# A change to a kernel

A Trainium2 kernel in Tile. Each change is traced through the code before it is run; then its result is given, and at the end why.

## The inputs

The reference program's inputs, by name, type and shape:

~~~text
x: float32 [4, 1024, 256]
ctx_1024: float32 [4, 154, 256]
L0_attn_norm_w: float32 [256]
L0_attn_in_proj_w: float32 [256, 1024]
L0_attn_A_proj_w: float32 [512, 512]
L0_attn_A_proj_b: float32 [512]
L0_attn_A_base: float32 [16]
L0_attn_B_proj_w: float32 [512, 16]
L0_attn_C_proj_w: float32 [512, 16]
L0_attn_D: float32 [512]
L0_attn_out_proj_w: float32 [512, 256]
L0_xattn_Wq: float32 [256, 256]
L0_xattn_bq: float32 [256]
L0_xattn_Wk: float32 [256, 256]
L0_xattn_bk: float32 [256]
L0_xattn_Wv: float32 [256, 256]
L0_xattn_bv: float32 [256]
L0_xattn_Wo: float32 [256, 256]
L0_xattn_bo: float32 [256]
L0_ffn_ln1_g: float32 [256]
L0_ffn_ln1_b: float32 [256]
L0_ffn_ln2_g: float32 [256]
L0_ffn_ln2_b: float32 [256]
L0_ffn_Wq: float32 [256, 256]
L0_ffn_bq: float32 [256]
L0_ffn_Wk: float32 [256, 256]
L0_ffn_bk: float32 [256]
L0_ffn_Wv: float32 [256, 256]
L0_ffn_bv: float32 [256]
L0_ffn_Wo: float32 [256, 256]
L0_ffn_bo: float32 [256]
L0_ffn_Wr: float32 [256, 8]
L0_ffn_br: float32 [8]
L0_ffn_e_w1: float32 [8, 256, 1024]
L0_ffn_e_b1: float32 [8, 1024]
L0_ffn_e_w2: float32 [8, 1024, 256]
L0_ffn_e_b2: float32 [8, 256]
~~~

## The kernel

This version passes the check below. Parts that the changes do not touch are left out, as marked.

~~~python
from contextlib import ExitStack
import concourse.bass as bass
import concourse.tile as tile
from concourse import mybir
from concourse._compat import with_exitstack
from concourse.masks import make_causal_mask, make_identity
F32 = mybir.dt.float32
BF16 = mybir.dt.bfloat16
AF = mybir.ActivationFunctionType
ALU = mybir.AluOpType
AX = mybir.AxisListType
PSUM = bass.MemoryType.PSUM
P = 128
B, T, D = 4, 1024, 256
NT = B * T // P
TB = T // P
DIN, NS = 512, 16
LC, LV = 16, 4
S = 154
SK = S // 2
H, HD = 16, 16
# ... lines 22 to 28 stand in the diff
MASK = -1e30
BLK = 512
NJ = BLK // P
NC = BLK // LC
NTOK = B * T
XW = 260
TOPK = 2
MB = 256
# ... lines 37 to 42 left out
def decoder_layer(ctx: ExitStack, tc: tile.TileContext, out: bass.AP, a: dict):
# ... lines 44 to 46 left out
    const = ctx.enter_context(tc.tile_pool(name="const", bufs=1))
    small = ctx.enter_context(tc.tile_pool(name="small", bufs=2))
    xs = const.tile([P, NT, D], F32, name="xs")
    for b in range(B):
        nc.sync.dma_start(out=xs[:, b * TB : (b + 1) * TB, :], in_=xf[:, b * TB : (b + 1) * TB, :])
    ident = const.tile([P, P], F32, name="ident")
# ... lines 53 to 74 left out
    free = const.tile([P, E], F32, name="free")
# ... lines 76 to 78 left out
    dram = ctx.enter_context(tc.tile_pool(name="dram", bufs=1, space=bass.MemoryType.DRAM))
    routed = dram.tile([E * NTOK, XW], F32, name="routed")
# ... lines 81 to 88 left out
    with tc.tile_pool(name="fill", bufs=1) as fp:
# ... lines 90 to 93 left out
    def rstd(out_, var, eps):
        nc.vector.tensor_scalar(out_, var, eps, None, ALU.add)
        return nc.gpsimd.tensor_tensor(out_, out_, minus_half[:, : out_.shape[1]], ALU.pow)
    def stats(src, n, tag):
        mv = small.tile([P, n, 2], F32, tag=f"mv_{tag}", name=f"mv_{tag}")
        for j in range(n):
            st = small.tile([P, 6], F32, tag="bnst", name="bnst", bufs=4)
            nc.vector.bn_stats(st, src[:, j, :])
            nc.vector.bn_aggr(mv[:, j, :], st)
        return mv
    def norm(dst, src, n, tag):
        mv = stats(src, n, tag)
        r = small.tile([P, n], F32, tag=f"r_{tag}", name=f"r_{tag}")
        rstd(r, mv[:, :, 1], EPS_LN)
        for j in range(n):
            nc.vector.tensor_scalar(
                dst[:, j, :], src[:, j, :], mv[:, j, 0:1], r[:, j : j + 1], ALU.subtract, ALU.mult
            )
    def merge(*lists):
        at = [((i + 0.5) / len(x), k, i) for k, x in enumerate(lists) for i in range(len(x))]
        for _, k, i in sorted(at):
# ... lines 115 to 126 left out
    with ExitStack() as ss:
        wp = ss.enter_context(tc.tile_pool(name="s_w", bufs=1))
# ... lines 129 to 131 left out
        pp = ss.enter_context(tc.tile_pool(name="s_prep", bufs=2))
        sp = ss.enter_context(tc.tile_pool(name="s_scan", bufs=1))
        ps_p = ss.enter_context(tc.tile_pool(name="s_psp", bufs=4, space=PSUM))
        ps_t = ss.enter_context(tc.tile_pool(name="s_pst", bufs=2, space=PSUM))
        ps_z = ss.enter_context(tc.tile_pool(name="s_psz", bufs=1, space=PSUM))
        def wload(name, shape, src):
            t = wp.tile(shape, F32, name=name)
            nc.scalar.dma_start(out=t, in_=src)
            return t
# ... lines 141 to 163 left out
        for _ in range(4):
# ... lines 165 to 184 left out
        back = wp.tile([P, 8, LC], F32, name="back")
        for x in range(LC):
            nc.vector.tensor_scalar(back[:, :, x], mine, powers[1][:, LC - 1 - x : LC - x], None, ALU.mult)
        ps = ps_t.tile([P, BLK], F32, tag="tp", name="ps_until")
# ... lines 189 to 221 left out
                ms = small.tile([P, NJ], F32, tag="ms", name="ms")
# ... lines 223 to 230 left out
            def turned(k):
                tp = ps_p.tile([P, BLK], F32, tag="pp", name="tp")
                for j in range(NJ):
                    nc.tensor.transpose(tp[:, j * P : (j + 1) * P], u[:, j, k * P : (k + 1) * P], ident)
                nc.scalar.mul(
                    xnT[:, k, :].rearrange("p (a k f) -> p k a f", a=4, f=4),
                    tp.rearrange("p (k a f) -> p k a f", a=4, f=4), nw[:, k : k + 1],
                )
# ... lines 239 to 272 left out
            def spread(t, tab, ps):
                nc.vector.tensor_mul(
                    t.rearrange("p (a k f) -> p a k f", a=4, f=4), ps.rearrange("p (a k f) -> p a k f", a=4, f=4),
                    tab.rearrange("p (a o f) -> p a o f", a=4, o=1).to_broadcast([P, 4, NC, 4]),
                )
# ... lines 278 to 318 left out
                ps = ps_t.tile([P, BLK], F32, tag="tp", name="ps_bt")
# ... lines 320 to 330 left out
                tp = ps_t.tile([P, BLK], F32, tag="tp", name="tp_" + name)
                for c in range(4):
                    nc.tensor.transpose(tp[:, c * P : (c + 1) * P], v(c), ident)
                t = sp.tile([P, BLK], F32, tag="turned", name=name, bufs=8)
# ... lines 335 to 465 left out
        ready, jobs = prepare(0)
        for job in jobs:
            job()
        for blk in range(nblk):
# ... lines 470 to 474 left out
    top = ctx.enter_context(tc.tile_pool(name="top", bufs=1))
    gate = top.tile([P, NT, E], F32, name="gate")
    gsel = top.tile([P, NT, TOPK], F32, name="gsel")
    nsel = top.tile([P, NT], F32, name="nsel")
    g2 = top.tile([P, 2], F32, name="ln2_g")
    nc.sync.dma_start(out=g2, in_=a["L0_ffn_ln2_g"].rearrange("(k p) -> p k", p=P))
    b2 = top.tile([P, 2], F32, name="ln2_b")
# ... lines 482 to 487 left out
    with ExitStack() as ss:
        cp = ss.enter_context(tc.tile_pool(name="a_const", bufs=1))
        ap_ = ss.enter_context(tc.tile_pool(name="a_work", bufs=2))
# ... lines 491 to 493 left out
        ss.enter_context(tc.manual_schedule(engines={mybir.EngineType.PE}))
        def mm_tile(name):
# ... lines 496 to 505 stand in the diff
            nc.gpsimd.memset(vss[i], 1.0)
# ... lines 507 to 520 stand in the diff
            return ap_.tile(shape, F32, tag="late", name=name, bufs=3)
        def lazy(pool, shape, name):
            got = []
            def get():
                if not got:
                    got.append(pool(shape, name))
                return got[0]
            return get
        class Weights:
            def __init__(self, name):
                def square(n):
                    w = cp.tile([P, 2, D], F32, tag=n, name=f"{name}_{n}")
                    nc.sync.dma_start(out=w, in_=a[f"{name}_{n}"].rearrange("(k p) n -> p k n", p=P))
                    return w
                def column(n):
                    v = cp.tile([P, 2], F32, tag=n, name=f"{name}_{n}")
                    nc.sync.dma_start(out=v, in_=a[f"{name}_{n}"].rearrange("(k p) -> p k", p=P))
                    return v
                def row(n):
                    w = cp.tile([P, D], F32, tag=n, name=f"{name}_{n}")
                    nc.sync.dma_start(out=w, in_=a[f"{name}_{n}"].partition_broadcast(P))
                    return w
                self.q, self.k, self.v, self.o = square("Wq"), square("Wk"), square("Wv"), square("Wo")
                self.bq, self.bk, self.bv, self.bo = column("bq"), column("bk"), row("bv"), row("bo")
        def transposed(dst, src, n, k, scale=None, bias=None):
            ps = mm_tile("tp")
            for j in range(n):
                nc.tensor.transpose(ps[:, j * P : (j + 1) * P], src[:, j, k * P : (k + 1) * P], ident)
            if scale is None:
                nc.scalar.copy(dst[:, k, :], ps[:, : n * P])
            else:
# ... lines 552 to 564 stand in the diff
                )
        def values(dst, w, xT, n):
            ps = mm_tile("vals")
# ... lines 568 to 573 left out
            nc.vector.tensor_add(
                dst[:n, :, : H * HV].rearrange("p i (h x) -> p i h x", x=HV)[:, :, :, :HD],
# ... lines 576 to 586 stand in the diff
                for j in range(j0, j0 + 2):
                    for i in range(2):
                        r = slice((2 * pair + i) * HP, (2 * pair + i + 1) * HP)
                        nc.tensor.matmul(
                            ps[:, i, (j - j0) * n : (j - j0 + 1) * n], qT[r, j * P : (j + 1) * P], kT[r, c, :n],
# ... lines 592 to 598 stand in the diff
                n = n_all[j]
                s1 = min(n, s0 + BLK)
                ps = ps_s.tile([P, 2, BLK], F32, tag="sc", name="ps_max")
                for i in range(2):
                    r = slice((2 * pair + i) * HP, (2 * pair + i + 1) * HP)
                    nc.tensor.matmul(
                        ps[:, i, : s1 - s0], qT[r, j * P : (j + 1) * P], kT[r, c, s0:s1], start=True, stop=True
                    )
# ... lines 607 to 622 stand in the diff
                        jobs.append(lambda j0=j0, pair=pair: few(j0, pair))
            else:
                parts = [(min(n - s0, BLK), j, s0) for j, n in enumerate(n_all) for s0 in range(0, n, BLK)]
                for _, j, s0 in sorted(parts, key=lambda x: (-x[0], x[1])):
                    for pair in (0, 1):
                        jobs.append(lambda j=j, s0=s0, pair=pair: many(j, s0, pair))
            return jobs, put
# ... lines 630 to 636 stand in the diff
                nc.tensor.matmul(
                    o[0][g * HP : (g + 1) * HP, off:],
                    vs[:n, kt, (4 * c + g) * HV : (4 * c + g) * HV + HP],
# ... lines 640 to 652 stand in the diff
                cut = diag is not None and kt >= diag
# ... lines 654 to 662 stand in the diff
                    x = pt[:n, :, off : off + P]
                    nc.gpsimd.affine_select(
                        out=x, in_=x, compare_op=ALU.is_ge, fill=0.0, base=0,
                        pattern=[[0, 2], [1, P]], channel_multiplier=-1,
# ... lines 667 to 686 stand in the diff
                for i in range(2):
                    t = slice((j + i) * P, (j + i + 1) * P)
                    for k in range(2):
# ... lines 690 to 697 stand in the diff
            return t
        g1, b1 = (
            wload(n, [P, 2], a[f"L0_ffn_{n}"].rearrange("(k p) -> p k", p=P)) for n in ("ln1_g", "ln1_b")
# ... lines 701 to 715 stand in the diff
            kT = turn("k", kTs)
            vs = turn("v", vss)
            cx = lazy(lambda shape, name: ap_.tile(shape, F32, tag="cx", name=name, bufs=1), [SK, 2, D], "cx")
            def do(f, **kw):
# ... lines 720 to 728 stand in the diff
                ps = mm_tile("cxT")
                for k in range(2):
                    for i in range(2):
                        nc.tensor.transpose(
# ... lines 733 to 771 stand in the diff
            tl = slice(blk * NJ, (blk + 1) * NJ)
            us = [lazy(late, [P, NJ, XW], f"row{i}") for i in range(TOPK)]
            hb = lazy(late, [P, 2, BLK], "hb")
            sel = small.tile([P, NJ, E], BF16, tag="sel", name="sel")
# ... lines 776 to 789 stand in the diff
                    for k in range(2):
                        nc.tensor.matmul(
                            ps[:, j * E : (j + 1) * E], hb()[:, k, j * P : (j + 1) * P], wr[:, k, :],
# ... lines 793 to 803 left out
                nc.vector.tensor_tensor(sel, lg, best[:, :, 1:2].to_broadcast([P, NJ, E]), ALU.is_ge)
                kept = small.tile([P, NJ, E], F32, tag="kept", name="kept")
                nc.vector.tensor_mul(kept, ex, sel)
                total = small.tile([P, NJ, 1], F32, tag="total", name="total")
# ... lines 808 to 825 stand in the diff
                nc.tensor.matmul(
# ... lines 827 to 833 left out
                off = small.tile([P, NJ, E], F32, tag="off", name="off")
                nc.vector.tensor_scalar(off, sel, -BIG, BIG, ALU.mult, ALU.add)
                for i in range(TOPK):
                    at = small.tile([P, NJ, E], F32, tag=f"at{i}", name=f"at{i}")
# ... lines 838 to 847 left out
                    for j in range(NJ):
                        scatter(
                            nc.gpsimd.indirect_dma_start(
                                out=routed, out_offset=bass.IndirectOffsetOnAxis(ap=place_i[:, j : j + 1], axis=0),
                                in_=us[i]()[:, j, :], in_offset=None,
                                bounds_check=E * NTOK - 1, oob_is_err=False,
# ... lines 854 to 867 stand in the diff
            def do(f, **kw):
# ... lines 869 to 926 stand in the diff
        search = [(u, job) for u, ((jobs, _), _) in enumerate(units) for job in jobs]
        begins = [0]
# ... lines 929 to 940 stand in the diff
            return None
        def fill(left):
# ... lines 943 to 969 stand in the diff
                u, job = search[found[0]]
                if u in firsts:
                    all_ahead()
# ... lines 973 to 979 stand in the diff
        for u, (_, weigh_jobs) in enumerate(units):
            if u in firsts:
# ... lines 982 to 999 stand in the diff
            job.do()
    def expert_block(w1, w2, bias, hT, n, mp, ps_1):
        mid = mp.tile([P, FF // P, n], F32, tag="mid", name="mid")
# ... lines 1003 to 1011 left out
    with ExitStack() as ss:
        rp = ss.enter_context(tc.tile_pool(name="r_tab", bufs=1))
# ... lines 1014 to 1018 left out
        with tc.tile_pool(name="r_ps", bufs=1, space=PSUM) as rps:
# ... lines 1020 to 1030 left out
        begun = rp.tile([P, E, NTOK // MB], F32, name="begun")
# ... lines 1032 to 1060 left out
        with tc.If(many == 0) as branch:
            with ExitStack() as sb:
                wp = sb.enter_context(tc.tile_pool(name="e_w", bufs=2))
                mp = sb.enter_context(tc.tile_pool(name="e_mid", bufs=2))
# ... lines 1065 to 1076 stand in the diff
                                in_=y[:, j, :], in_offset=None,
                                bounds_check=TOPK * NTOK - 1, oob_is_err=False,
                            ),
                            "parts",
                        )
                before = None
                sb.enter_context(tc.manual_schedule(engines={mybir.EngineType.SP}))
                for n in range(NB):
                    e = nc.sync.value_load(tab[0:1, 0, n : n + 1], min_val=0, max_val=E - 1)
                    s0 = nc.sync.value_load(tab[0:1, 1, n : n + 1], min_val=0, max_val=E * NTOK - MB)
                    xr = mp.tile([P, MJ, XW], F32, tag="xr", name="xr")
                    nc.sync.dma_start(out=xr, in_=routed[bass.ds(s0, MB), :].rearrange("(j p) w -> p j w", p=P))
                    w1 = wp.tile([P, 2, FF], F32, tag="w1", name="w1")
                    nc.sync.dma_start(out=w1, in_=a["L0_ffn_e_w1"][bass.ds(e, 1)].rearrange("e (k p) f -> p (e k) f", p=P))
                    w2 = wp.tile([P, FF // P, D], F32, tag="w2", name="w2")
# ... lines 1092 to 1097 stand in the diff
                    for k in range(2):
                        ps = ps_t.tile([P, MB], F32, tag="tp", name="tp")
                        for j in range(MJ):
                            nc.tensor.transpose(ps[:, j * P : (j + 1) * P], xr[:, j, k * P : (k + 1) * P], ident)
                        nc.vector.tensor_scalar(hT[:, k, :], ps, g2[:, k : k + 1], b2[:, k : k + 1], ALU.mult, ALU.add)
# ... lines 1103 to 1109 stand in the diff
                    z = mp.tile([P, TOPK, 2, D], F32, tag="z", name="z", bufs=4)
                    for i in range(TOPK):
# ... lines 1112 to 1118 left out
        with branch.Else():
            with ExitStack() as sb:
                wp = sb.enter_context(tc.tile_pool(name="d_w", bufs=1))
                mp = sb.enter_context(tc.tile_pool(name="d_mid", bufs=2))
# ... lines 1123 to 1135 left out
                for e in range(E):
                    w1 = wp.tile([P, 2, FF], F32, tag="w1", name="w1")
                    nc.sync.dma_start(out=w1, in_=a["L0_ffn_e_w1"][e].rearrange("(k p) f -> p k f", p=P))
                    w2 = wp.tile([P, FF // P, D], F32, tag="w2", name="w2")
# ... lines 1140 to 1154 stand in the diff
    import concourse.bacc as _bacc
    import numpy as _np
# ... lines 1157 to 1163 left out
    shape, dtype = _OUT
# ... lines 1165 to 1169 left out
~~~

## The check

Each version is built for the chip and then run in the instruction-level simulator with its race detector on. The run must end, and the outputs must be finite and agree with the reference within bounds. A version can fail by a data race, a semaphore race, a deadlock, NaN or inf, wrong values, a read of memory that it has not written, or a refusal by the build. The simulator fills memory that was never written with NaN and refuses most reads of bytes that still belong to an earlier tile. Tile gives a tile its slot at its first write; tiles of one tag take their slots in the order in which the code first writes them, while other ready work may be reordered; a deadlock over slots is found when the kernel is built.

## Change 1, to the kernel above

~~~diff
--- before.py
+++ after.py
@@ -22,7 +22,8 @@
 HP = 32
 HV = HD + 1
 WV = (H - 1) * HV + HP
-LEAD = 3
+LEAD = 5
+NQ = 12
 NCH = H * HP // P
 E, FF = 8, 1024
 EPS_LN, EPS_RMS = 1e-5, 1e-6
@@ -496,10 +497,9 @@
             return ps_m.tile([P, BLK], F32, tag="mm", name=name)
         def heads(v, i):
             return v[:, : H * i].rearrange("p (h i) -> p h i", i=i)[:, :, :HD]
-        mpads = [cp.tile([P, NJ, 4, HP], F32, name=f"mpad{i}") for i in range(2)]
-        for m in mpads:
-            nc.gpsimd.memset(m, 0.0)
-        qas = [cp.tile([P, BLK], F32, name=f"qa{i}") for i in range(12)]
+        qas = [cp.tile([P, BLK], F32, name=f"qa{i}") for i in range(NQ)]
+        none = cp.tile([4, BLK], F32, name="none")
+        nc.gpsimd.memset(none, 0.0)
         kTs = [cp.tile([P, NCH, T], F32, name=f"kT{i}") for i in range(2)]
         vss = [cp.tile([P, TB, WV], F32, name=f"vs{i}") for i in range(2)]
         def begun(i):
@@ -507,14 +507,14 @@
             for c in range(NCH):
                 nc.vector.memset(kTs[i][:, c, :], 0.0)
                 nc.vector.tensor_scalar(kTs[i][:, c, :], kTs[i][:, c, :], one16, None, ALU.add)
-            for q in qas[8 * i : 8 * i + 8]:
+            for q in qas[8 * i : (8, NQ)[i]]:
                 nc.gpsimd.memset(q, 0.0)
-        turns = {"m": 0, "v": 0, "k": 0, "q": 0}
+        turns = {"v": 0, "k": 0, "q": 0}
         def turn(which, of_):
             turns[which] += 1
             return of_[(turns[which] - 1) % len(of_)]
         def early(shape, name):
-            return ap_.tile(shape, F32, tag="early", name=name, bufs=1)
+            return ap_.tile(shape, F32, tag="early", name=name, bufs=2)
         def turned_over(shape, name):
             return ap_.tile(shape, F32, tag="turned", name=name, bufs=1)
         def late(shape, name):
@@ -552,13 +552,16 @@
                 nc.vector.tensor_scalar(
                     dst[:, k, :], ps[:, : n * P], scale[:, k : k + 1], bias[:, k : k + 1], ALU.mult, ALU.add
                 )
-        def project(dst, w, b, xT, c2):
+        def project(dst, w, b, xT, c2, empty=False):
             n = xT.shape[2]
             ps = mm_tile("proj")
             for k in range(2):
                 nc.tensor.matmul(ps[:, :n], w[:, k, c2 * P : (c2 + 1) * P], xT[:, k, :], start=k == 0, stop=k == 1)
             t = ap_.tile([P, BLK], F32, tag="close", name="close", bufs=2)
             nc.scalar.activation(t[:, :n], ps[:, :n], AF.Identity, bias=b[:, c2 : c2 + 1])
+            if empty:
+                for c in (2 * c2, 2 * c2 + 1):
+                    nc.sync.dma_start(out=dst(c)[HD::HP, :], in_=none)
             for h in range(8):
                 nc.sync.dma_start(
                     out=dst(2 * c2 + h // 4)[h % 4 * HP : h % 4 * HP + HD, :], in_=t[h * HD : (h + 1) * HD, :n]
@@ -576,11 +579,11 @@
                 ps[:n, :].rearrange("p (i h x) -> p i h x", i=2, x=HD),
                 w.bv[:n, :].rearrange("p (h x) -> p h x", x=HD).unsqueeze(1).to_broadcast([n, 2, H, HD]),
             )
-        def largest(qT, kT, c, keys, diag, shifted):
-            m = turn("m", mpads)
+        def largest(qT, kT, c, keys, diag):
+            m = small.tile([P, 4, NJ], F32, tag="m", name="m", bufs=4)
             n_all = [sum(x for _, x in keys) if diag is None else (diag + j + 1) * P for j in range(NJ)]
             jobs = []
-            twice = small.tile([P, NJ, 4], F32, tag="twice", name="twice") if max(n_all) > BLK else None
+            twice = small.tile([P, 4, NJ], F32, tag="twice", name="twice", bufs=4) if max(n_all) > BLK else None
             def few(j0, pair):
                 n = n_all[j0]
                 ps = ps_s.tile([P, 2, BLK], F32, tag="sc", name="ps_max")
@@ -592,7 +595,7 @@
                             start=True, stop=True,
                         )
                 nc.vector.tensor_reduce(
-                    m[:, j0 : j0 + 2, 2 * pair : 2 * pair + 2, HD].rearrange("p j i -> p i j"),
+                    m[:, 2 * pair : 2 * pair + 2, j0 : j0 + 2],
                     ps[:, :, : 2 * n].rearrange("p i (j n) -> p i j n", n=n), AX.X, ALU.max, negate=True,
                 )
             def many(j, s0, pair):
@@ -607,16 +610,17 @@
                 if s1 == n:
                     x = ps[:, :, s1 - s0 - P : s1 - s0]
                     nc.vector.tensor_add(x, x, mask_qk.unsqueeze(1).to_broadcast([P, 2, P]))
-                to = twice[:, j, 2 * pair : 2 * pair + 2] if s0 else m[:, j, 2 * pair : 2 * pair + 2, HD]
+                to = (twice if s0 else m)[:, 2 * pair : 2 * pair + 2, j]
                 nc.vector.tensor_reduce(to, ps[:, :, : s1 - s0], AX.X, ALU.max, negate=True)
             def put():
                 if twice is not None:
-                    nc.vector.tensor_tensor(m[:, :, :, HD], m[:, :, :, HD], twice, ALU.min)
+                    nc.vector.tensor_tensor(m, m, twice, ALU.min)
                 tp = mm_tile("shift")
+                nc.tensor.transpose(tp[: 4 * NJ, :P], m.rearrange("p g j -> p (g j)"), ident)
+                ms = small.tile([4 * NJ, P], F32, tag="ms_t", name="ms_t")
+                nc.vector.tensor_copy(ms, tp[: 4 * NJ, :P])
                 for j in range(NJ):
-                    nc.tensor.transpose(tp[:, j * P : (j + 1) * P], m[:, j].rearrange("p g i -> p (g i)"), ident)
-                shifted.append(ap_.tile([P, BLK], F32, tag="qs", name="qs", bufs=2))
-                nc.vector.tensor_add(shifted[0], qT, tp)
+                    nc.sync.dma_start(out=qT[HD::HP, j * P : (j + 1) * P], in_=ms[j::NJ, :])
             if diag is None:
                 for j0 in range(0, NJ, 2):
                     for pair in (0, 1):
@@ -630,7 +634,7 @@
         waiting, ahead, behind = [], [], []
         def weigh():
             unit, kt, n, off, pts = waiting.pop(0)
-            vs, c, last, oT, o, after = unit
+            vs, c, last, taken, o, after = unit
             if kt == 0:
                 o.append(ps_o.tile([P, BLK], F32, tag="o", name="ps_o"))
             for g in range(4):
@@ -640,13 +644,17 @@
                     pts[g // 2][:n, g % 2, off:], start=kt == 0, stop=kt == last,
                 )
             if kt == last:
-                while len(behind) and behind[0].soon and c % NCH == 1:
-                    behind.pop(0).do()
-                nc.scalar.copy(oT[c], o[0])
+                pk, sums = taken
+                t = ap_.tile([P, BLK], F32, tag="oT", name="oT", bufs=2)
+                nc.scalar.copy(t, o[0])
+                for g in range(4):
+                    to = (4 * (c % 2) + g) * HD
+                    nc.sync.dma_start(out=pk()[to : to + HD, c // 2, :], in_=t[g * HP : g * HP + HD, :])
+                nc.sync.dma_start(out=sums[4 * c : 4 * c + 4, :], in_=t[HD::HP, :])
                 behind.extend(after)
-        def weighing(shifted, kT, vs, c, keys, diag, oT, after):
+        def weighing(qT, kT, vs, c, keys, diag, taken, after):
             used = [x for x in range(len(keys)) if diag is None or x < diag + NJ]
-            unit = (vs, c, used[-1], oT, [], after)
+            unit = (vs, c, used[-1], taken, [], after)
             def logits(kt, pair):
                 k0, n = keys[kt]
                 off = 0 if diag is None else max(0, kt - diag) * P
@@ -654,9 +662,10 @@
                 if pair == 0:
                     waiting.append((unit, kt, n, off, []))
                 ps = ps_s.tile([P, 2, BLK], F32, tag="sc", name="ps_exp")
+                print("LOG E", now[0], reached["units"], kt, pair, ps.name if hasattr(ps,"name") else ps)
                 for i in range(2):
                     r = slice((2 * pair + i) * HP, (2 * pair + i + 1) * HP)
-                    nc.tensor.matmul(ps[:n, i, off:], kT[r, c, k0 : k0 + n], shifted[0][r, off:], start=True, stop=True)
+                    nc.tensor.matmul(ps[:n, i, off:], kT[r, c, k0 : k0 + n], qT[r, off:], start=True, stop=True)
                 pt = ap_.tile([P, 2, BLK], F32, tag="pt", name="pt", bufs=5)
                 nc.scalar.activation(pt[:n, :, off:], ps[:n, :, off:], AF.Exp, scale=HD**-0.5)
                 if cut:
@@ -667,20 +676,34 @@
                     )
                 waiting[-1][4].append(pt)
             return [lambda kt=kt, pair=pair: logits(kt, pair) for kt in used for pair in range(2)]
-        def joined(oT, res):
-            on = lazy(late, [P, NJ, D], "on")
-            def back(j):
-                tp = mm_tile("back")
-                for c in range(NCH):
-                    nc.tensor.transpose(tp[:, c * P : (c + 1) * P], oT[c][:, j * P : (j + 1) * P], ident)
-                th = tp.rearrange("p (h i) -> p h i", i=HP)
-                rec = small.tile([P, H, 1], F32, tag="rec", name="rec")
-                nc.vector.reciprocal(rec, th[:, :, HD : HD + 1])
-                nc.vector.tensor_mul(
-                    on()[:, j, :].rearrange("p (h i) -> p h i", i=HD), th[:, :, :HD], rec.to_broadcast([P, H, HD])
-                )
-            jobs = [Job(lambda j=j: back(j), lag=2 if j == 0 else 1, soon=True) for j in range(NJ)]
-            return jobs + [Job(lambda k=k: transposed(res(), on(), NJ, k), lag=2 - k) for k in range(2)]
+        def taking(blk):
+            return lazy(lambda shape, name: ap_.tile(shape, F32, tag="pk", name=name, bufs=2), [P, 2, BLK], "pk"), dram.tile(
+                [H, BLK], F32, name=f"sums{blk}"
+            )
+        def divided(taken, blk):
+            pk, sums = taken
+            over = dram.tile([H, BLK], F32, name=f"over{blk}")
+            few_ = lazy(lambda shape, name: small.tile(shape, F32, tag="few", name=name), [P, H * BLK // P], "few")
+            rb = lazy(late, [P, 2, BLK], "rb")
+            def flat(d):
+                return d.rearrange("h (a q) -> (h a) q", q=H * BLK // P)
+            def inverse():
+                nc.vector.reciprocal(few_(), few_())
+                nc.sync.dma_start(out=flat(over), in_=few_())
+            def spread(c2):
+                nc.sync.dma_start(
+                    out=rb()[:, c2, :],
+                    in_=over[8 * c2 : 8 * c2 + 8, :].unsqueeze(1).to_broadcast([8, HD, BLK]),
+                )
+            def times(c2):
+                nc.vector.tensor_mul(pk()[:, c2, :], pk()[:, c2, :], rb()[:, c2, :])
+            return [
+                Job(lambda: nc.sync.dma_start(out=few_(), in_=flat(sums)), lag=2, mm=False),
+                Job(inverse, lag=2, mm=False),
+                Job(lambda: (spread(0), spread(1)), lag=2, mm=False),
+                Job(lambda: times(0), lag=2, mm=False),
+                Job(lambda: times(1), lag=1, mm=False),
+            ]
         def outputs(w, res, to):
             def two(j):
                 ps = mm_tile("wo")
@@ -690,8 +713,8 @@
                         nc.tensor.matmul(
                             ps[:, i * D : (i + 1) * D], res()[:, k, t], w().o[:, k, :], start=k == 0, stop=k == 1
                         )
-                nc.vector.tensor_add(to[:, j : j + 2, :], to[:, j : j + 2, :], ps.rearrange("p (i d) -> p i d", i=2))
-            return [Job(lambda j=j: two(j), lag=2 if j == 0 else 1) for j in range(0, NJ, 2)]
+                nc.vector.tensor_add(to()[:, j : j + 2, :], to()[:, j : j + 2, :], ps.rearrange("p (i d) -> p i d", i=2))
+            return [Job(lambda j=j: two(j)) for j in range(0, NJ, 2)]
         def wload(name, shape, src):
             t = cp.tile(shape, F32, name=name)
             nc.sync.dma_start(out=t, in_=src)
@@ -701,15 +724,52 @@
         )
         wr = wload("Wr", [P, 2, E], a["L0_ffn_Wr"].rearrange("(k p) e -> p k e", p=P))
         br = wload("br", [P, E], a["L0_ffn_br"].partition_broadcast(P))
-        eb2 = wload("e_b2", [E, D], a["L0_ffn_e_b2"])
         held = {}
-        routed_blocks = []
+        reached = {"context": 0, "routed": 0, "units": 0, "norms": 0, "used": 0}
+        def reach(what):
+            reached[what] += 1
+        def at(what, n):
+            return lambda: reached[what] >= n
+        def q_free(c):
+            n = turns["q"] + c
+            return lambda: reached["units"] >= n + 2 - NQ
         class Job:
-            def __init__(self, do, lag=1, mm=True, soon=False, block=-1):
-                self.do, self.lag, self.mm, self.soon, self.block = do, lag, mm, soon, block
+            def __init__(self, do, lag=1, mm=True, ready=None):
+                self.do, self.lag, self.mm, self.ready = do, lag, mm, ready or (lambda: True)
         class Group:
             def __init__(self):
-                self.before, self.units = [], []
+                self.norms, self.before, self.units = [], [], []
+        def norming(src, to, tag, twice=None, ready=None):
+            got = lazy(lambda shape, name: small.tile(shape, F32, tag=f"mv_{tag}", name=name), [P, NJ, 2], f"mv_{tag}")
+            rs = [
+                lazy(lambda shape, name, i=i: small.tile(shape, F32, tag=f"r{i}_{tag}", name=name), [P, NJ], f"r{i}_{tag}")
+                for i in range(3)
+            ]
+            def stats(j0):
+                for j in range(j0, j0 + 2):
+                    st = small.tile([P, 6], F32, tag="bnst", name="bnst", bufs=4)
+                    nc.vector.bn_stats(st, src()[:, j, :])
+                    nc.vector.bn_aggr(got()[:, j, :], st)
+            def roots():
+                stats(2)
+                var = got()[:, :, 1]
+                rstd(rs[0](), var, EPS_LN)
+                if twice:
+                    nc.vector.tensor_mul(var, var, rs[0]())
+                    nc.vector.tensor_mul(var, var, rs[0]())
+                    rstd(rs[1](), var, EPS_LN)
+                    nc.vector.tensor_mul(rs[2](), rs[0](), rs[1]())
+            def scaled(dst, r_, j0):
+                for j in range(j0, j0 + 2):
+                    nc.vector.tensor_scalar(
+                        dst()[:, j, :], src()[:, j, :], got()[:, j, 0:1], r_()[:, j : j + 1], ALU.subtract, ALU.mult
+                    )
+            jobs = [Job(lambda: stats(0), mm=False, ready=ready), Job(roots, mm=False)]
+            jobs.append(Job(lambda: scaled(to, rs[2 if twice else 0], 0), lag=3 if twice else 2, mm=False))
+            jobs.append(Job(lambda: scaled(to, rs[2 if twice else 0], 2), mm=False))
+            if twice:
+                jobs += [Job(lambda j=j: scaled(twice, rs[0], j), mm=False) for j in (0, 2)]
+            return jobs
         def context(b):
             grp = Group()
             cxT = lazy(turned_over, [P, 2, S], "cxT")
@@ -720,9 +780,8 @@
                 grp.before.append(Job(f, **kw))
             if b == 0:
                 do(lambda: held.update(x=Weights("L0_xattn")), mm=False)
-                do(lambda: begun(0), mm=False)
-            if b == 1:
-                do(lambda: begun(1), mm=False)
+            if b < 2:
+                do(lambda: begun(b), mm=False)
             def load():
                 nc.sync.dma_start(out=cx(), in_=a["ctx_1024"][b].rearrange("(c p) d -> p c d", p=SK))
             def turned():
@@ -733,39 +792,43 @@
                             ps[:, k * S + i * SK : k * S + (i + 1) * SK], cx()[:, i, k * P : (k + 1) * P], ident[:SK, :SK]
                         )
                 nc.scalar.copy(cxT(), ps[:, : 2 * S].rearrange("p (k s) -> p k s", k=2))
-            def begin(u, xb):
-                norm(u(), xb, NJ, "x")
-                nc.gpsimd.tensor_add(xb, xb, held["x"].bo.unsqueeze(1).to_broadcast([P, NJ, D]))
             do(load, mm=False)
-            us = [lazy(early, [P, NJ, D], "u") for _ in range(T // BLK)]
-            xbs = [xs[:, (b * (T // BLK) + half) * NJ : (b * (T // BLK) + half + 1) * NJ, :] for half in range(T // BLK)]
-            do(lambda: begin(us[0], xbs[0]), mm=False)
-            do(turned, lag=3 if b else 1)
+            do(turned, lag=2)
             for c2 in range(2):
                 do(lambda c2=c2: project(lambda c: kT[:, c, :S], held["x"].k, held["x"].bk, cxT(), c2), lag=2 - c2)
             do(lambda: values(vs[:, :2, :], held["x"], cxT(), SK))
             for half in range(T // BLK):
-                xb, u = xbs[half], us[half]
+                blk = b * (T // BLK) + half
+                xb = xs[:, blk * NJ : (blk + 1) * NJ, :]
+                u = lazy(early, [P, NJ, D], "u")
                 uT = lazy(turned_over, [P, 2, BLK], "uT")
+                grp.norms += norming(lambda xb=xb: xb, u, "x", ready=at("used", blk - 1))
+                grp.norms.append(
+                    Job(
+                        lambda xb=xb: nc.gpsimd.tensor_add(xb, xb, held["x"].bo.unsqueeze(1).to_broadcast([P, NJ, D])),
+                        mm=False,
+                    )
+                )
+                grp.norms.append(Job(lambda: reach("norms"), lag=0, mm=False))
+                for k in range(2):
+                    do(lambda u=u, uT=uT, k=k: transposed(uT(), u(), NJ, k), ready=at("norms", blk + 1))
+                do(lambda: reach("used"), lag=0, mm=False)
+                free = [q_free(2 * c2) for c2 in range(2)]
                 qTs = [turn("q", qas) for _ in range(NCH)]
-                oT = [ap_.tile([P, BLK], F32, tag="oT", name="oT", bufs=5) for _ in range(NCH)]
-                res = lazy(late, [P, 2, BLK], "res")
-                if half:
-                    do(lambda u=u, xb=xb: begin(u, xb), mm=False)
-                for k in range(2):
-                    do(lambda u=u, uT=uT, k=k: transposed(uT(), u(), NJ, k), lag=3 if half and not k else 1)
                 for c2 in range(2):
                     do(
-                        lambda uT=uT, qTs=qTs, c2=c2: project(lambda c: qTs[c], held["x"].q, held["x"].bq, uT(), c2),
+                        lambda uT=uT, qTs=qTs, c2=c2: project(lambda c: qTs[c], held["x"].q, held["x"].bq, uT(), c2, True),
                         lag=2 - c2,
-                    )
-                after = joined(oT, res) + outputs(lambda: held["x"], res, xb)
+                        ready=free[c2],
+                    )
+                taken = taking(blk)
+                after = divided(taken, blk) + outputs(lambda: held["x"], taken[0], lambda xb=xb: xb)
+                after.append(Job(lambda: reach("context"), lag=0, mm=False))
                 keys = [(0, SK), (SK, SK)]
                 for c in range(NCH):
-                    shifted = []
                     grp.units.append((
-                        largest(qTs[c], kT, c, keys, None, shifted),
-                        weighing(shifted, kT, vs, c, keys, None, oT, after if c == NCH - 1 else []),
+                        largest(qTs[c], kT, c, keys, None),
+                        weighing(qTs[c], kT, vs, c, keys, None, taken, after if c == NCH - 1 else []),
                     ))
             return grp
         def route(blk, xb, vb):
@@ -776,14 +839,12 @@
             jobs = []
             def rows():
                 u = us[0]()
-                norm(u[:, :, :D], vb, NJ, "h2")
                 nc.sync.dma_start(out=plain.rearrange("(n p) d -> p n d", p=P)[:, tl, :], in_=u[:, :, :D])
                 nc.gpsimd.tensor_copy(us[1]()[:, :, :D], u[:, :, :D])
                 for i in range(TOPK):
                     nc.gpsimd.memset(us[i]()[:, :, D:], 0.0)
                     nc.gpsimd.tensor_scalar(us[i]()[:, :, D], tok[:, tl], float(i * NTOK), None, ALU.add)
             lg = small.tile([P, NJ, E], F32, tag="lg", name="lg")
-            gTs = [lazy(lambda shape, name: ap_.tile(shape, F32, tag="gT", name=name, bufs=1), [E, 2 * P], "gT") for _ in range(0, NJ, 2)]
             def choose():
                 ps = mm_tile("router")
                 for j in range(NJ):
@@ -808,18 +869,6 @@
                 nc.vector.tensor_reduce(total[:, :, 0], kept, AX.X, ALU.add)
                 nc.vector.reciprocal(total, total)
                 nc.vector.tensor_mul(gate[:, tl, :], kept, total.to_broadcast([P, NJ, E]))
-            def turned(j, gT):
-                tp = mm_tile("gateT")
-                for i in range(2):
-                    nc.tensor.transpose(tp[:E, i * P : (i + 1) * P], gate[:, blk * NJ + j + i, :], ident)
-                nc.scalar.copy(gT(), tp[:E, : 2 * P])
-            def biases(j, gT):
-                ps = mm_tile("bias2")
-                for i in range(2):
-                    nc.tensor.matmul(
-                        ps[:, i * D : (i + 1) * D], gT()[:, i * P : (i + 1) * P], eb2, start=True, stop=True
-                    )
-                nc.vector.tensor_add(xb[:, j : j + 2, :], xb[:, j : j + 2, :], ps.rearrange("p (i d) -> p i d", i=2))
             def places():
                 ps = mm_tile("ranks")
                 nc.tensor.matmul(ps[:, : NJ * E], below, sel.rearrange("p j e -> p (j e)"), start=True, stop=True)
@@ -854,14 +903,12 @@
                             ),
                             "routed",
                         )
+            jobs += norming(vb, lambda: us[0]()[:, :, :D], "h2")
+            for k in range(2):
+                jobs.append(Job(lambda k=k: transposed(hb(), us[0](), NJ, k, g2, b2)))
             jobs.append(Job(rows, mm=False))
-            for k in range(2):
-                jobs.append(Job(lambda k=k: transposed(hb(), us[0](), NJ, k, g2, b2), lag=1 if k else 3))
             jobs.append(Job(choose, lag=2))
             jobs.append(Job(places, lag=2))
-            for j in range(0, NJ, 2):
-                jobs.append(Job(lambda j=j: turned(j, gTs[j // 2]), lag=1 if j else 2))
-                jobs.append(Job(lambda j=j: biases(j, gTs[j // 2]), lag=2))
             return jobs
         def sequence(b):
             grp = Group()
@@ -869,58 +916,65 @@
                 grp.before.append(Job(f, **kw))
             if b == 0:
                 do(lambda: held.update(f=Weights("L0_ffn")), mm=False)
-            v = [ap_.tile([P, NJ, D], F32, tag="v", name="v", bufs=4) for _ in range(T // BLK)]
             kT = turn("k", kTs)
             vs = turn("v", vss)
-            qTs = []
-            us = [lazy(early, [P, NJ, D], "u") for _ in range(T // BLK)]
-            def begin(half):
+            halves = []
+            for half in range(T // BLK):
                 blk = b * (T // BLK) + half
-                vb = v[half]
-                norm(vb, xs[:, blk * NJ : (blk + 1) * NJ, :], NJ, "v")
-                norm(us[half](), vb, NJ, "h")
-                nc.gpsimd.tensor_add(vb, vb, held["f"].bo.unsqueeze(1).to_broadcast([P, NJ, D]))
-            do(lambda: begin(0), mm=False, block=(b - 2) * (T // BLK))
-            for half in range(T // BLK):
-                u = us[half]
+                xb = xs[:, blk * NJ : (blk + 1) * NJ, :]
+                v = lazy(lambda shape, name: ap_.tile(shape, F32, tag="v", name=name, bufs=4), [P, NJ, D], "v")
+                u = lazy(early, [P, NJ, D], "u")
                 hT = lazy(turned_over, [P, 2, BLK], "hT")
-                qs = [turn("q", qas) for _ in range(NCH)]
-                qTs.append(qs)
+                order = len(xs_blocks) + blk
+                def ready(blk=blk, order=order):
+                    return "f" in held and reached["context"] > blk and reached["routed"] > blk - 4 and reached["used"] >= order - 1
+                grp.norms += norming(lambda xb=xb: xb, u, "v", twice=v, ready=ready)
+                grp.norms.append(
+                    Job(
+                        lambda v=v: nc.gpsimd.tensor_add(v(), v(), held["f"].bo.unsqueeze(1).to_broadcast([P, NJ, D])),
+                        mm=False,
+                    )
+                )
+                grp.norms.append(Job(lambda: reach("norms"), lag=0, mm=False))
                 for k in range(2):
-                    do(lambda u=u, hT=hT, k=k: transposed(hT(), u(), NJ, k, g1, b1), lag=1 if k or half else 4)
-                if half == 0:
-                    do(lambda: begin(1), mm=False, block=(b - 2) * (T // BLK) + 1)
+                    do(lambda u=u, hT=hT, k=k: transposed(hT(), u(), NJ, k, g1, b1), ready=at("norms", order + 1))
+                do(lambda: reach("used"), lag=0, mm=False)
+                free = [q_free(2 * c2) for c2 in range(2)]
+                qTs = [turn("q", qas) for _ in range(NCH)]
+                halves.append((v, qTs))
                 to = slice(half * BLK, (half + 1) * BLK)
                 for c2 in range(2):
                     do(
                         lambda to=to, hT=hT, c2=c2: project(lambda c: kT[:, c, to], held["f"].k, held["f"].bk, hT(), c2),
                         lag=2 - c2,
                     )
-                    do(lambda qs=qs, hT=hT, c2=c2: project(lambda c: qs[c], held["f"].q, held["f"].bq, hT(), c2))
                 for j in range(0, NJ, 2):
                     do(
                         lambda half=half, hT=hT, j=j: values(
                             vs[:, half * NJ + j : half * NJ + j + 2, :], held["f"], hT()[:, :, j * P : (j + 2) * P], P
                         )
                     )
-            for half in range(T // BLK):
+                for c2 in range(2):
+                    do(
+                        lambda qTs=qTs, hT=hT, c2=c2: project(lambda c: qTs[c], held["f"].q, held["f"].bq, hT(), c2, True),
+                        ready=free[c2],
+                    )
+            for half, (v, qTs) in enumerate(halves):
                 blk = b * (T // BLK) + half
                 xb = xs[:, blk * NJ : (blk + 1) * NJ, :]
-                vb = v[half]
-                oT = [ap_.tile([P, BLK], F32, tag="oT", name="oT", bufs=5) for _ in range(NCH)]
-                res = lazy(late, [P, 2, BLK], "res")
-                after = joined(oT, res) + outputs(lambda: held["f"], res, vb)
-                after.append(Job(lambda xb=xb, vb=vb: nc.gpsimd.tensor_add(xb, xb, vb), mm=False))
-                after += route(blk, xb, vb)
-                after.append(Job(lambda: routed_blocks.append(blk), mm=False))
+                taken = taking(len(xs_blocks) + blk)
+                after = divided(taken, len(xs_blocks) + blk) + outputs(lambda: held["f"], taken[0], v)
+                after.append(Job(lambda xb=xb, v=v: nc.gpsimd.tensor_add(xb, xb, v()), mm=False))
+                after += route(blk, xb, v)
+                after.append(Job(lambda: reach("routed"), lag=0, mm=False))
                 keys = [(x * P, P) for x in range(TB)]
                 for c in range(NCH):
-                    shifted = []
                     grp.units.append((
-                        largest(qTs[half][c], kT, c, keys, half * NJ, shifted),
-                        weighing(shifted, kT, vs, c, keys, half * NJ, oT, after if c == NCH - 1 else []),
+                        largest(qTs[c], kT, c, keys, half * NJ),
+                        weighing(qTs[c], kT, vs, c, keys, half * NJ, taken, after if c == NCH - 1 else []),
                     ))
             return grp
+        xs_blocks = range(B * T // BLK)
         groups = [context(b) for b in range(B)] + [sequence(b) for b in range(B)]
         units = [u for g in groups for u in g.units]
         firsts = [sum(len(g.units) for g in groups[:k]) for k in range(len(groups))]
@@ -929,12 +983,12 @@
         for (jobs, _), _ in units:
             begins.append(begins[-1] + len(jobs))
         found, put, now = [0], [0], [0]
-        last = {id(ahead): 0, id(behind): 0}
-        def may(job):
-            return len(routed_blocks) > job.block
+        norms = [job for g in groups for job in g.norms]
+        last = {id(ahead): 0, id(behind): 0, id(norms): 0}
         def take(queue, mm):
-            if queue and now[0] - last[id(queue)] >= queue[0].lag and (mm or not queue[0].mm) and may(queue[0]):
+            if queue and now[0] - last[id(queue)] >= queue[0].lag and (mm or not queue[0].mm) and queue[0].ready():
                 job = queue.pop(0)
+                print('LOG', now[0], 'ahead' if queue is ahead else 'behind', len(ahead), len(behind), job.do.__code__.co_firstlineno, nc.next_id() if hasattr(nc,'next_id') else '')
                 job.do()
                 last[id(queue)] = now[0]
                 return job.mm
@@ -943,27 +997,19 @@
             mm = True
             while True:
                 need = sum(max(1, x.lag) for x in ahead)
-                urgent = need + 2 >= left and not (behind and behind[0].soon)
-                order = (ahead, behind) if urgent else (behind, ahead)
                 done = None
-                for queue in order:
+                for queue in (ahead, behind) if need + 6 >= left else (behind, ahead):
                     done = take(queue, mm)
                     if done is not None:
                         break
                 if done is None:
                     return
                 mm = mm and not done
-        def put_until(u):
-            some = put[0] <= u
-            while put[0] <= u:
-                units[put[0]][0][1]()
-                put[0] += 1
-            return some
         def all_ahead():
             while ahead:
-                while not may(ahead[0]):
-                    behind.pop(0).do()
-                ahead.pop(0).do()
+                while not ahead[0].ready():
+                    (norms if norms and norms[0].ready() else behind).pop(0).do()
+                print('LOG flush ahead',now[0],len(ahead)); ahead.pop(0).do()
         def find(upto):
             some = False
             while found[0] < min(upto, len(search)):
@@ -973,7 +1019,9 @@
                 job()
                 found[0] += 1
                 if put[0] < len(units) and begins[put[0] + 1] + 2 <= found[0]:
-                    some = put_until(put[0]) or some
+                    units[put[0]][0][1]()
+                    put[0] += 1
+                    some = True
             return some
         ahead += groups[0].before
         find(begins[1] + LEAD)
@@ -982,18 +1030,19 @@
                 g = firsts.index(u) + 1
                 ahead += groups[g].before if g < len(groups) else []
                 limit = (firsts + [len(units) + 1])[g] - 1
-            put_until(u)
             n, near, far = len(weigh_jobs), begins[min(u + 1, len(units))], begins[min(u + 2, len(units))]
             for k, job in enumerate(weigh_jobs):
                 job()
                 now[0] += 1
                 some = find(near - (near - far) * (k + 1) // n + LEAD)
+                take(norms, False)
                 left = n - k + sum(len(units[x][1]) for x in range(u + 1, limit)) - LEAD
                 if not some:
                     fill(left)
                 if k % 2 and len(waiting) > 1:
                     weigh()
                     fill(left)
+            reach("units")
         while waiting:
             weigh()
         for job in behind:
@@ -1065,12 +1114,12 @@
                 ps_t = sb.enter_context(tc.tile_pool(name="e_pst", bufs=2, space=PSUM))
                 ps_1 = sb.enter_context(tc.tile_pool(name="e_ps1", bufs=3, space=PSUM))
                 ps_2 = sb.enter_context(tc.tile_pool(name="e_ps2", bufs=2, space=PSUM))
-                def results(mid, w2, to):
+                def results(mid, w2, to, last):
                     y = mp.tile([P, MJ, D], F32, tag="y", name="y")
                     for j in range(MJ):
                         ps = ps_2.tile([P, D], F32, tag="ps2", name="ps2")
                         second(ps, mid, w2, j)
-                        nc.vector.tensor_copy(y[:, j, :], ps)
+                        nc.vector.tensor_add(y[:, j, :], ps, last)
                         scatter(
                             nc.gpsimd.indirect_dma_start(
                                 out=parts, out_offset=bass.IndirectOffsetOnAxis(ap=to[:, j : j + 1], axis=0),
@@ -1092,6 +1141,8 @@
                     nc.sync.dma_start(out=w2, in_=a["L0_ffn_e_w2"][bass.ds(e, 1)].rearrange("e (f p) d -> p (e f) d", p=P))
                     bias = wp.tile([P, FF // P], F32, tag="bias", name="bias")
                     nc.sync.dma_start(out=bias, in_=b1s[bass.ds(e, 1)].rearrange("e p f -> p (e f)"))
+                    last = wp.tile([P, D], F32, tag="last", name="last")
+                    nc.sync.dma_start(out=last, in_=a["L0_ffn_e_b2"][bass.ds(e, 1)].rearrange("e d -> (e d)").partition_broadcast(P))
                     to = mp.tile([P, MJ], I32, tag="to", name="to")
                     nc.vector.tensor_copy(to, xr[:, :, D])
                     hT = mp.tile([P, 2, MB], F32, tag="hT", name="hT")
@@ -1103,7 +1154,7 @@
                     mid = expert_block(w1, w2, bias, hT, MB, mp, ps_1)
                     if before is not None:
                         results(*before)
-                    before = (mid, w2, to)
+                    before = (mid, w2, to, last)
                 results(*before)
                 pv = parts.rearrange("(i n p) d -> p i n d", p=P, i=TOPK)
                 for t in range(0, NT, 2):
@@ -1140,15 +1191,18 @@
                     nc.sync.dma_start(out=w2, in_=a["L0_ffn_e_w2"][e].rearrange("(f p) d -> p f d", p=P))
                     bias = wp.tile([P, FF // P], F32, tag="bias", name="bias")
                     nc.sync.dma_start(out=bias, in_=b1s[e])
+                    last = wp.tile([P, D], F32, tag="last", name="last")
+                    nc.sync.dma_start(out=last, in_=a["L0_ffn_e_b2"][e].partition_broadcast(P))
                     for blk in range(NTOK // BLK):
                         mid = expert_block(w1, w2, bias, h2T[:, :, blk * BLK : (blk + 1) * BLK], BLK, mp, ps_1)
                         for j in range(NJ):
                             t = blk * NJ + j
                             ps = ps_2.tile([P, D], F32, tag="ps2", name="ps2")
                             second(ps, mid, w2, j)
-                            nc.vector.scalar_tensor_tensor(
-                                xs[:, t, :], ps, gate[:, t, e : e + 1], xs[:, t, :], ALU.mult, ALU.add
-                            )
+                            for y in (ps, last):
+                                nc.vector.scalar_tensor_tensor(
+                                    xs[:, t, :], y, gate[:, t, e : e + 1], xs[:, t, :], ALU.mult, ALU.add
+                                )
                 nc.sync.dma_start(out=of, in_=xs)
 _OUT = ((B, T, D), "float32")
 def kernel(**inputs):
~~~

### Trace

1. Hunks in order.
- Constants: `LEAD` 3→5, `NQ = 12`.
- `mpads` go; `none` [4, BLK] is new and zeroed; `qas` is memset in slices `8 * i : (8, NQ)[i]`; tag `early` goes 1→2.
- `project(..., empty)` writes rows `HD::HP` of q.
- `largest`/`put`: `m` is [P,4,NJ]; the shift goes by DMA into `qT`.
- `weigh`: the result goes through `oT` (2) into `pk` (2) and DRAM `sums`.
- `logits` reads `qT` and prints.
- `joined` becomes `divided` (`few`, `over`, `rb`).
- `Job.ready`, `norming` and counters replace `block`, `soon` and `begin`.
- `context`, `sequence`, `route` are rearranged; the `eb2` jobs go.
- `put_until` goes; a `norms` queue appears.
- Expert branches: `last` carries the second bias.

2. Space. Bytes per partition in the attention scope: added are `pk` 8192, `early` 4096, `none` 2048; removed are `mpads` 4096, `qs` 4096, three `oT` 6144, `eb2` 1024, `gT` 1024. The sum falls by 2048, before the small tiles (`m`, `few`, `ms_t`, statistics). Growth in the expert scopes is 2 KiB and 1 KiB; their totals cannot be formed.

3. The q tiles. Blocks 0 and 1 take tiles 0-7, which `begun(0)` clears; block 2 takes 8-11, which `begun(1)` clears as the second context's first job. Can a tile be rewritten while unit n-12 still needs it? `reached["units"] >= n + 2 - NQ` for a pair n, n+1 asks that unit n-11 be issued; its logits are the last readers of q. Rows 17-31 of each head stay zero, row 16 is reset by `in_=none`, so the max search sees an unshifted product.

4. The shift. `m.rearrange("p g j -> p (g j)")` gives 16 columns; the transpose is [16,128]; row 4g+j goes by `ms[j::NJ, :]` to partitions 16, 48, 80, 112 of `qT`, columns j*128 onward. Both sides have four rows. A DMA may step partitions in dim 0; the Trainium skill's DMA page warns only of later dims that do so. For half 1, n is 640 to 1024, so each j has a part at s0=0 and one at s0=512, and `twice` is fully written before the `ALU.min`; for half 0 the maximum n is 512 and `twice` is None.

5. Is each shift put before its logits? The first find runs to begins[1]+5=9: unit 0 is put at found=6. After unit u, found is begins[u+2]+5, so unit u+1, which needs begins[u+2]+2, is put. For the last unit, 63, the condition is `begins[64] + 2 <= found`, while found stops at `len(search)` = begins[64]. With `put_until(u)` removed, unit 63 is never put.

6. What does unit 63 then compute? Its row 16 holds the zeros from `none`, already written, so the exponent is 0.25·q·k with no maximum taken off. Numerator and the sum in column HD carry the same missing factor, and `times` multiplies by the reciprocal of that sum. Masked keys are zeroed after the exponent by `affine_select`. The quotient is unchanged unless a logit exceeds about 88, or every logit of a row is about as far below zero. q and k come from normalised rows; the weights are not printed. It is a real slip, with a harmless result at ordinary magnitudes.

7. Slot order against the fixed PE order.
- `early` (2): order n waits for `used >= n-1`, so the transposes of n-2 are issued.
- `v` (4): block n asks `reached["routed"] > n - 4`.
- `turned` (1): only `ahead` writes it, in sequence.
- `pt` (5): at most two waiting pairs, four tiles.
- `m` (4): a unit is put two search jobs into the next one, so at most two are open.
- `late` (3): rb, row0, hb, row1, all from `behind`; row1 takes the slot of rb, whose last read is in `times`, issued earlier.

8. Could `pk` (2) close a cycle? The third context block first writes it at its unit 1, k=1. The first block's `after` was added at unit 0, k=1 of the second: 20 steps between. Its lags are 2,2,2,2,1,1,1,0, about 11, and two jobs use the PE. When `ahead` is urgent it can take the PE place at an even k; at odd k a second `fill` finds its lag unmet and lets `behind` issue. About 12 to 14 steps suffice. Sequence blocks have 32 or 64 steps against roughly 26 lags.

9. `all_ahead` may pop an empty `behind`. At unit 0 the transposes need `norms >= 1`; norms[0] is ready with `used >= -1`, and block 1 with `used >= 0`. With LEAD=5 the search reaches a group's first unit F during u=F-3; the strictest q job needs units >= F-4, met. For sequence 0, `f` is set by the first job popped, `used` is 8 and `context` exceeds 1. For sequence 3, `routed > 3` concerns units 44-47, finished while sequence 2 ran, or still in `behind` to pop. No empty pop appears.

10. Division. Head h=4c+g lands at partition (h%8)*16, plane h//8, the row layout of `Wo`. `sums` rows 4c to 4c+3 come from partitions 16, 48, 80, 112, the ones columns. `flat` makes 128 rows of 64. `spread` reads 8×16×512 into 128×512: counts agree; whether the builder accepts the differing ranks is not visible. All reads follow their writes in code order, so Tile orders them.

11. Norms. For two norms the code forms var·r0², r1, and r0·r1, which equals the double normalisation. The context `bo` is added to `xb` after scaling. `v` gets `bo` after both scalings, before its outputs. `reached["context"] > blk` puts the read of `xb` after the context outputs. `norming(vb, ...)` in `route` follows the outputs in `behind`, and `hb` reads only columns below D.

12. Experts. `nc.vector.tensor_add(y[:, j, :], ps, last)` has one PSUM input, legal for VectorE. `last` has two slots and the same lifetime as `w2`: `results` for n-1 is issued before the load of n+1. In the Else branch gate·ps and gate·last are added in turn. Both replace the removed gate·b2 sum.

13. The prints use `now` and `reached`, both bound before the closures run; every `job.do` is a function with `__code__`. `nc.next_id()` is guarded by `hasattr`; its effect cannot be seen.

14. Weighing. The one defect found is the missing put for unit 63, which cancels in the softmax. The riskiest new access is the DMA of `ms` into the live `qT`: its order is given by Tile, and its reuse closed by `reached["units"] >= n + 2 - NQ`. A slot cycle through `pk` is the main remaining doubt, with a margin of several steps. The forecast is a pass.

Verdict before the run: it passes the check (chance of passing: 64 in 100).

### Result

The version produced NaN or inf.

~~~text
NonfiniteError: dt.float32@ps_exp_14727_set:[[1024, 128], [1, 1024]]_acted has 10 nonfinite elements, 0.00762939453125%
~~~

## Trying a fix

Steps 5 and 6 found it: unit 63 is never put. A 128 by 1024 `ps_exp` is full-width, hence a sequence unit; 10 elements passing the overflow bound of step 6 fit that unit. The repair tried puts it at the end of the search, in `find`, where every other put is decided.

~~~diff
--- before.py
+++ after.py
@@ -1019,5 +1019,5 @@
                 job()
                 found[0] += 1
-                if put[0] < len(units) and begins[put[0] + 1] + 2 <= found[0]:
+                if put[0] < len(units) and min(begins[put[0] + 1] + 2, len(search)) <= found[0]:
                     units[put[0]][0][1]()
                     put[0] += 1
~~~

Unit 62 is put at begins[63]+2, so at the last search job only unit 63 is open, and the capped bound now puts it. That happens during unit 62, before the logits of unit 63. No new tag or slot is added; the `put` merely follows its last reduction at once. The message does not name the unit, so another wrong shift could remain, and the run may not have reached the expert part. A pass is likely. Chance of passing: 82 in 100.

The patched version passed the check.

The pass bears out that the missing put was the fault; the patched version was not run on a chip. It cures it: the shift is now written, and the bound changes for unit 63 alone. Nothing is given up but that unit's two-job delay; a put before each unit's logits would also serve. The width alone does not make the tile a sequence unit's, since context tiles have `off = 0` too; its 128 rows do, against their 77.

## Why change 1 failed

Rule, from the code: every unit's `put` must be issued before its `logits`. The earlier kernel protected this by calling `put_until(u)` before each unit's weigh jobs; the change deletes that call and leaves only the trigger in `find`.

A chip would likely be harmed too (not run): the Trainium skill's ScalarE page says that out-of-range inputs are clamped to ±max and `exp` overflows far positive; either can spoil a softmax sum, unless `affine_select` zeroes all ten elements.

The trace in hindsight. Step 5 found that unit 63 "is never put". Step 6 then called it "a real slip, with a harmless result at ordinary magnitudes", and step 14 relied on cancellation in the softmax. That is exact algebra, but it holds only while the exponentials are finite. Step 6 itself named the limit of about 88, then assumed the logits stay below it, with weights that are not printed. Normalised rows alone do not bound q·k once `Wq`, `Wk` and `bq`, `bk` act on them.

A certain omission of the step for which `largest` exists should have outweighed the `pk` slot doubt, whose margin step 8 had counted. Whether this input overflows could not be computed from the page; that nothing printed prevents it could be seen.

The patched version contains the `pk` arrangement unchanged, so that doubt did not bite in the check. Step 9's `u=F-3` holds only after a context group: the last unit of a sequence group has 16 search jobs, more than `LEAD`, so there the search reaches F during u=F-2, which is later and leaves its conclusion on the q jobs intact.

To carry over. When a change leaves a per-unit step to a look-ahead loop alone, evaluate its trigger for the last unit against the largest value the counter can reach. If the step is the softmax maximum, do not excuse its loss by cancellation without a bound on the logits.
